# A change to a kernel

A Trainium2 kernel in raw Bass. Each change is traced through the code before it is run; then its result is given, and at the end why.

## The inputs

From the reference program:

~~~python
kernel_name = 'mk_cond_resid_d1_seqx_r8_565f58'
_drawn_inputs = setup_inputs
def setup_inputs(seed: int=0):
    np.random.seed(seed)
    _w = jnp.asarray
    def _rec_inputs():
        import jax
        import jax.numpy as jnp
        _rk = jax.random.key(seed)
        x = -0.0003929 + 0.9999 * jax.random.normal(jax.random.fold_in(_rk, 1), (32, 128, 128), jnp.float32)
        _lenS = 128 - jax.random.randint(jax.random.fold_in(_rk, 7), (32,), 0, max(1, 128 // 4) + 1, jnp.int32)
        _lenS2 = 128 - jax.random.randint(jax.random.fold_in(_rk, 8), (32,), 0, max(1, 128 // 4) + 1, jnp.int32)
        itok_B_0_7 = jax.random.randint(jax.random.fold_in(_rk, 11), (32,), 0, 8, jnp.int32)
        return (x, itok_B_0_7)
    x, itok_B_0_7 = _rec_inputs()
    def _L0_cond_setup():
        import jax, jax.numpy as jnp
        import numpy as np
        B, S, D, F = (32, 64, 128, 512)
        R_COMMON, R_DOMAIN, E = (16, 16, 8)
        ALPHA = 2.0
        def _expert_lora(x, expert_ids, Wa, Wb):
            Ab = Wa[expert_ids]
            Bb = Wb[expert_ids]
            low = jnp.einsum('bsd,brd->bsr', x, Ab)
            return ALPHA * jnp.einsum('bsr,bor->bso', low, Bb)
        key = jax.random.key(seed)
        ks = jax.random.split(key, 12)
        sd = lambda k, shape: jax.random.normal(k, shape, dtype=jnp.float32) * (1.0 / np.sqrt(shape[-1]))
        return {'hidden_states': jax.random.normal(ks[0], (B, S, D), dtype=jnp.float32), 'expert_ids': jax.random.randint(ks[1], (B,), 0, E, dtype=jnp.int32), 'wi': sd(ks[2], (F, D)), 'wo': sd(ks[3], (D, F)), 'common_wi_a': sd(ks[4], (R_COMMON, D)), 'common_wi_b': sd(ks[5], (F, R_COMMON)), 'common_wo_a': sd(ks[6], (R_COMMON, F)), 'common_wo_b': sd(ks[7], (D, R_COMMON)), 'experts_wi_a': sd(ks[8], (E, R_DOMAIN, D)), 'experts_wi_b': sd(ks[9], (F, R_DOMAIN)) * jnp.ones((E, 1, 1)) * 0.0 + sd(ks[9], (E, F, R_DOMAIN)), 'experts_wo_a': sd(ks[10], (E, R_DOMAIN, F)), 'experts_wo_b': sd(ks[11], (E, D, R_DOMAIN))}
    _L0_cond_all = _L0_cond_setup()
    _L0_cond_in = {k: v for k, v in _L0_cond_all.items() if k in ('wi', 'wo', 'common_wi_a', 'common_wi_b', 'common_wo_a', 'common_wo_b', 'experts_wi_a', 'experts_wi_b', 'experts_wo_a', 'experts_wo_b')}
    del _L0_cond_all
    return {'x': x, 'itok_B_0_7': itok_B_0_7, 'L0_cond_wi': _L0_cond_in['wi'], 'L0_cond_wo': _L0_cond_in['wo'], 'L0_cond_common_wi_a': _L0_cond_in['common_wi_a'], 'L0_cond_common_wi_b': _L0_cond_in['common_wi_b'], 'L0_cond_common_wo_a': _L0_cond_in['common_wo_a'], 'L0_cond_common_wo_b': _L0_cond_in['common_wo_b'], 'L0_cond_experts_wi_a': _L0_cond_in['experts_wi_a'], 'L0_cond_experts_wi_b': _L0_cond_in['experts_wi_b'], 'L0_cond_experts_wo_a': _L0_cond_in['experts_wo_a'], 'L0_cond_experts_wo_b': _L0_cond_in['experts_wo_b']}
def setup_inputs(seed=0):
    import zlib
    import numpy as np
    out = dict(_drawn_inputs(seed))
    spreads = {}
    factors = {}
    for name, (base, spread) in spreads.items():
        noise = np.random.default_rng([zlib.crc32(name.encode()), seed]).standard_normal(out[name].shape)
        drawn = base * np.exp(spread * noise) if base else spread * noise
        out[name] = jnp.asarray(drawn.astype(out[name].dtype))
    for name, factor in factors.items():
        out[name] = (out[name] * factor).astype(out[name].dtype)
    return out
~~~

## The kernel

This version passes the check below. Lines that stand in the diff are not repeated here, as marked.

~~~python
import concourse.bass as bass
# ... lines 2 to 19 stand in the diff
    ctx = ExitStack()
    with ctx:
        def sb(name, shape, dt):
            return ctx.enter_context(nc.sbuf_tensor(name, shape, dt))
        def bank(name):
            return ctx.enter_context(nc.psum_tensor(name, [128, 512], F32))
# ... lines 26 to 380 stand in the diff
    import numpy as np
    import concourse.bacc as bacc
    from concourse.bass_utils import run_bass_kernel_spmd
# ... lines 384 to 406 stand in the diff
    }
# ... lines 408 to 414 stand in the diff
~~~

## The check

Each version is built for the chip and then run in the instruction-level simulator with its race detector on. The run must end, and the outputs must be finite and agree with the reference within bounds. A version can fail by a data race, a semaphore race, a deadlock, NaN or inf, wrong values, a read of memory that it has not written, or a refusal by the build. The simulator fills memory that was never written with NaN and refuses most reads of bytes that still belong to an earlier tile. The race detector takes semaphore waits and drains, with what follows from them, as order. Queue order serves between TensorE's matmuls and transposes, except in the row-tile case below; on another engine it does not order a compute instruction's write after an earlier compute instruction's read, whatever the distance. It also counts as data races, when nothing orders them, two engines on one PSUM bank and 32-partition quadrant, reads included; two matmuls from different row tiles of one tiling mode into one bank and quadrant; and two Pool instructions in which different Q7 cores both read or both write the same 16 partitions, the cores being counted from each operand's start partition. A wait on an engine's compute instruction covers its earlier compute instructions. Most reads of SBUF or PSUM bytes last written under another tensor's name are refused, padding included.

## Change 1, to the kernel above

~~~diff
--- before.py
+++ after.py
@@ -2,18 +2,17 @@
 import concourse.mybir as mybir
 B, S, D, F, R, E = 32, 128, 128, 512, 16, 8
 ALPHA = 2.0
-ROWS = 4
-GROUPS = B // ROWS
-PAIRS = ROWS // 2
-TOK = ROWS * S
 CH = F // 128
-BLK = 4 * R
+HALF = E // 2
+STACK = (HALF + 1) * R
+UP_AHEAD = 8
+UP_BANKS = 4
+OUT_PAIRS = B // 2
 EPAIRS = E // 2
 FOLD = 3 * 2 * R
 FOLDS = 2 * CH
-P_WI, P_EA, P_MASK, P_END = 0, F, F + E * R, F + E * R + 4
-C_IA, C_IB, C_OA, C_OB, C_END = 0, D, D + F, D + 2 * F, 2 * D + 2 * F
-def build(nc, x_t, x, ids, packed, common, ei_b, eo_a, eo_b, wo_t, out):
+WARM_UP = 6
+def build(nc, x_t, x, ids, wi_t, up_factors, co, eo_a, eo_b, wo_t, out):
     F32, F32R, I32 = mybir.dt.float32, mybir.dt.float32r, mybir.dt.int32
     ALU, ACT = mybir.AluOpType, mybir.ActivationFunctionType
     from contextlib import ExitStack
@@ -26,355 +25,233 @@
         def sem(name):
             return ctx.enter_context(nc.semaphore(name))
         ids_sb = sb("ids_sb", [1, B], I32)
-        xt_sb = sb("xt_sb", [128, GROUPS, TOK], F32)
-        x_sb = sb("x_sb", [128, 2, GROUPS // 2, ROWS, D], F32)
-        packed_sb = sb("packed_sb", [128, P_END], F32)
-        common_sb = sb("common_sb", [R, C_END], F32)
+        xt_sb = sb("xt_sb", [128, B, S], F32)
+        x_sb = sb("x_sb", [128, B, D], F32)
+        wi_sb = sb("wi_sb", [128, F], F32)
+        up_b = sb("up_b", [STACK, 2, F], F32)
+        up_a = sb("up_a", [STACK, 2, HALF, D], F32)
+        co_sb = sb("co_sb", [R, F + D], F32)
         eo_a_sb = sb("eo_a_sb", [FOLD, EPAIRS, F], F32)
         eo_b_sb = sb("eo_b_sb", [FOLD, EPAIRS, 2, D], F32)
         wo_sb = sb("wo_sb", [128, CH, D], F32)
-        ei_b_raw = sb("ei_b_raw", [128, 2, PAIRS, F], F32)
-        w1 = sb("w1", [128, F], F32)
-        w1_hi = sb("w1_hi", [128, F], F32R)
-        w1_lo = sb("w1_lo", [128, F], F32R)
+        w1 = sb("w1", [128, E, F], F32)
+        w2 = sb("w2", [128, E, CH, D], F32)
         wo_common = sb("wo_common", [128, CH, D], F32)
-        eo_a_hi = sb("eo_a_hi", [FOLD, EPAIRS, F], F32R)
-        eo_b_hi = sb("eo_b_hi", [FOLD, EPAIRS, 2, D], F32R)
         fold_a = sb("fold_a", [FOLD, EPAIRS, F], F32R)
         fold_b = sb("fold_b", [FOLD, EPAIRS, 2, D], F32R)
-        w2 = sb("w2", [128, E, CH, D], F32)
-        ea_blocks = sb("ea_blocks", [128, E, 2, R, 4], F32R)
-        pair_a = sb("pair_a", [128, 2, PAIRS, 2, 2 * BLK], F32R)
-        ei_b_hi = sb("ei_b_hi", [128, PAIRS, F], F32R)
-        pair_b = sb("pair_b", [128, 2, PAIRS, F], F32R)
-        x_hi = sb("x_hi", [128, 2, TOK], F32R)
-        x_lo = sb("x_lo", [128, 2, TOK], F32R)
-        low_hi = sb("low_hi", [128, TOK], F32R)
-        low_blocks = sb("low_blocks", [128, 2, PAIRS, 2, S], F32R)
-        hidden = sb("hidden", [128, 2, CH, TOK], F32)
-        out_sb = sb("out_sb", [128, 2, ROWS, D], F32)
-        up_ps = [bank(f"up_ps{c}") for c in range(CH)]
-        low_ps = bank("low_ps")
+        row_w1 = sb("row_w1", [128, UP_BANKS, F], F32)
+        zeros = sb("zeros", [128, 512], F32R)
+        hidden = sb("hidden", [128, UP_AHEAD, CH, S], F32)
+        out_sb = sb("out_sb", [128, 2, 2, D], F32)
+        up_ps = [bank(f"up_ps{k}") for k in range(UP_BANKS)]
         down_ps = [bank(f"down_ps{p}") for p in range(2)]
-        fold_ps = bank("fold_ps")
-        w2_ps = [down_ps[1], fold_ps, down_ps[0]]
-        ids_in, common_in, packed_in = sem("ids_in"), sem("common_in"), sem("packed_in")
-        x0_in, x1_in, xt_in = sem("x0_in"), sem("x1_in"), sem("xt_in")
-        eo_in, wo_in = sem("eo_in"), sem("wo_in")
-        ei_b_in = [[sem(f"ei_b_in{p}{q}") for q in range(PAIRS)] for p in range(2)]
-        w1_product, wo_product, w2_product = sem("w1_product"), sem("wo_product"), sem("w2_product")
-        low_product = sem("low_product")
+        w2_ps = [bank(f"w2_ps{k}") for k in range(2)]
+        ids_in, wi_in, co_in, wo_in = sem("ids_in"), sem("wi_in"), sem("co_in"), sem("wo_in")
+        up_b_in = [sem(f"up_b_in{h}") for h in range(2)]
+        up_a_in = [sem(f"up_a_in{h}") for h in range(2)]
+        eo_a_in, eo_b_in = sem("eo_a_in"), sem("eo_b_in")
+        xt_first_in, xt_rest_in, x_in = sem("xt_first_in"), sem("xt_rest_in"), sem("x_in")
+        w1_product = sem("w1_product")
+        wo_product = sem("wo_product")
+        w2_product = sem("w2_product")
         up_product = sem("up_product")
         down_product = sem("down_product")
-        w1_hi_made, ea_hi_made, eo_hi_made = sem("w1_hi_made"), sem("ea_hi_made"), sem("eo_hi_made")
-        x_hi_made = sem("x_hi_made")
-        ei_b_hi_made = sem("ei_b_hi_made")
-        low_hi_made = sem("low_hi_made")
+        fold_a_rounded, fold_b_rounded = sem("fold_a_rounded"), sem("fold_b_rounded")
+        first_w1_made = sem("first_w1_made")
         hidden_made = sem("hidden_made")
-        w1_made, w1_lo_made, ea_made = sem("w1_made"), sem("w1_lo_made"), sem("ea_made")
-        wo_common_made, fold_made, w2_made = sem("wo_common_made"), sem("fold_made"), sem("w2_made")
-        x_lo_made = sem("x_lo_made")
-        pair_a_made = sem("pair_a_made")
-        pair_b_made = sem("pair_b_made")
-        low_made = sem("low_made")
+        w1_made = sem("w1_made")
+        wo_common_made = sem("wo_common_made")
+        w2_made = sem("w2_made")
         out_made = sem("out_made")
-        zeroed = sem("zeroed")
-        out_slot = [sem(f"out_slot{p}") for p in range(2)]
-        ea = packed_sb[:, P_EA:P_MASK].rearrange("p (e r) -> p e r", e=E)
-        def minus_one_on(k, rows=slice(0, 128)):
-            return packed_sb[rows, P_MASK + k:P_MASK + k + 1]
-        P1_LOW, B_LOW, FOLD_A_LOW, FOLD_B_LOW = range(4)
+        zeroed, fold_a_made, fold_b_made = sem("zeroed"), sem("fold_a_made"), sem("fold_b_made")
+        row_w1_made = sem("row_w1_made")
+        stored = [sem(f"stored{p}") for p in range(2)]
         block = ctx.enter_context(nc.Block())
         @block.sync
         def _(sp):
-            sp.dma_start(ids_sb[:, :], ids).then_inc(ids_in, 16)
-            sp.dma_start(common_sb[:, :], common).then_inc(common_in, 16)
-            def gather_ei_b(g, p):
-                for r in range(ROWS):
-                    q = r // 2
-                    e = sp.value_load(ids_sb[0:1, bass.ds(g * ROWS + r, 1)], min_val=0, max_val=E - 1)
-                    src = bass.AP(ei_b.tensor, e * (R * F), [[F, R], [0, 4], [1, F]])
-                    at = BLK * (r % 2)
-                    sp.dma_start(ei_b_raw[at:at + BLK, p, q, :], src).then_inc(ei_b_in[p][q], 16)
-            def store(g, p):
-                sp.wait_ge(out_made, g + 1)
-                sp.dma_start(out[:, bass.ds(g, 1), :, :].rearrange("t g r d -> t (g r) d"),
-                             out_sb[:, p, :, :]).then_inc(out_slot[p], 16)
-            sp.wait_ge(ids_in, 16)
-            gather_ei_b(0, 0)
-            gather_ei_b(1, 1)
+            for h in range(2):
+                sp.dma_start(up_b[:, h, :], up_factors[h, :, 0:F]).then_inc(up_b_in[h], 16)
+                sp.dma_start(up_a[:, h, :, :].rearrange("p e d -> p (e d)"),
+                             up_factors[h, :, F:F + HALF * D]).then_inc(up_a_in[h], 16)
+            sp.dma_start(eo_b_sb[:, :, :, :].rearrange("p a e d -> p (a e d)"),
+                         bass.AP(eo_b.tensor, 0, [[0, 3], [EPAIRS * 2 * D, 2 * R], [1, EPAIRS * 2 * D]]))\
+                .then_inc(eo_b_in, 16)
+            sp.dma_start(eo_a_sb[:, :, :].rearrange("p a f -> p (a f)"),
+                         bass.AP(eo_a.tensor, 0, [[0, 3], [EPAIRS * F, 2 * R], [1, EPAIRS * F]]))\
+                .then_inc(eo_a_in, 16)
+            sp.dma_start(xt_sb[:, 0:UP_AHEAD // 2, :], x_t[:, 0:UP_AHEAD // 2, :]).then_inc(xt_first_in, 16)
+            sp.dma_start(wo_sb[:, :, :], wo_t).then_inc(wo_in, 16)
+            sp.dma_start(xt_sb[:, UP_AHEAD // 2:B, :], x_t[:, UP_AHEAD // 2:B, :]).then_inc(xt_rest_in, 16)
+            sp.dma_start(x_sb[:, :, :], x).then_inc(x_in, 16)
+            with sp.Fori(0, OUT_PAIRS // 2) as i:
+                for p in range(2):
+                    n = i * 2 + p
+                    sp.wait_ge(out_made, n + 1)
+                    sp.dma_start(out[:, bass.ds(n, 1), :, :].rearrange("t n r d -> t (n r) d"),
+                                 out_sb[:, p, :, :]).then_inc(stored[p], 16)
             for p in range(2):
-                sp.dma_start(x_sb[:, p, :, :, :], x[:, p, :, :, :]).then_inc(out_slot[p], 16)
-            sp.wait_ge(pair_b_made, PAIRS)
-            gather_ei_b(2, 0)
-            with sp.Fori(0, (GROUPS - 4) // 2) as i:
-                for k in range(2):
-                    g = i * 2 + (k + 3)
-                    sp.wait_ge(pair_b_made, g * PAIRS - PAIRS)
-                    gather_ei_b(g, 1 - k)
-                    store(g - 3, k)
-            sp.wait_ge(pair_b_made, (GROUPS - 2) * PAIRS)
-            gather_ei_b(GROUPS - 1, 1)
-            for g in range(GROUPS - 4, GROUPS):
-                store(g, g % 2)
-            for p in range(2):
-                sp.wait_ge(out_slot[p], 16 + 16 * (GROUPS // 2))
+                sp.wait_ge(stored[p], 16 * (OUT_PAIRS // 2))
         @block.gpsimd
         def _(pool):
-            for raw, src, n in ((eo_a_sb[:, :, :].rearrange("p a f -> p (a f)"), eo_a, EPAIRS * F),
-                                (eo_b_sb[:, :, :, :].rearrange("p a e d -> p (a e d)"), eo_b, EPAIRS * 2 * D)):
-                pool.dma_start(raw, bass.AP(src.tensor, 0, [[n, 2 * R], [0, 3], [1, n]])).then_inc(eo_in, 16)
-            pool.dma_start(wo_sb[:, :, :], wo_t).then_inc(wo_in, 16)
-            pool.memset(ea_blocks[:, :, 1, :, 0:3].bitcast(F32), 0.0).then_inc(zeroed, 1)
-            pool.memset(low_blocks[:, :, :, :, :].bitcast(F32), 0.0).then_inc(zeroed, 1)
-            def gather_ea(g, p):
-                for r in range(ROWS):
-                    e = pool.value_load(ids_sb[0:1, bass.ds(g * ROWS + r, 1)], min_val=0, max_val=E - 1)
-                    pool.tensor_copy(pair_a[:, p, r // 2, :, BLK * (r % 2):BLK * (r % 2) + BLK],
-                                     ea_blocks[:, bass.ds(e, 1), :, :, :].rearrange("p e w r b -> p (e w) (r b)"))\
-                        .then_inc(pair_a_made, 1)
+            pool.memset(zeros[:, :].bitcast(F32), 0.0).then_inc(zeroed, 1)
+            low = slice(2 * 2 * R, 3 * 2 * R)
+            pool.wait_ge(zeroed, 1)
+            pool.wait_ge(fold_b_rounded, 1)
+            pool.tensor_tensor(fold_b[low, :, :, :].rearrange("p a e d -> p (a e d)"),
+                               eo_b_sb[low, :, :, :].rearrange("p a e d -> p (a e d)"),
+                               fold_b[low, :, :, :].rearrange("p a e d -> p (a e d)"), ALU.subtract)\
+                .then_inc(fold_b_made, 1)
+            low = slice(2 * R, 2 * 2 * R)
+            pool.wait_ge(fold_b_made, 1)
+            for h in range(2):
+                cols = slice(h * F // 2, (h + 1) * F // 2)
+                pool.wait_ge(fold_a_rounded, h + 1)
+                pool.tensor_tensor(fold_a[low, :, cols], eo_a_sb[low, :, cols], fold_a[low, :, cols], ALU.subtract)\
+                    .then_inc(fold_a_made, 1)
+            pool.wait_ge(fold_a_made, 2)
             pool.wait_ge(ids_in, 16)
-            pool.wait_ge(zeroed, 2)
-            pool.wait_ge(ea_hi_made, 2)
-            pool.wait_ge(ea_made, 1)
-            gather_ea(0, 0)
-            pool.dma_start(xt_sb[:, 2:GROUPS, :], x_t[:, 2:GROUPS, :]).then_inc(xt_in, 16)
-            gather_ea(1, 1)
-            with pool.Fori(0, (GROUPS - 2) // 2) as i:
-                for k in range(2):
-                    g = i * 2 + (k + 2)
-                    pool.wait_ge(low_product, g - 1)
-                    gather_ea(g, k)
+            pool.wait_ge(w1_made, E)
+            with pool.Fori(1, B // UP_BANKS) as i:
+                for k in range(UP_BANKS):
+                    j = i * UP_BANKS + k
+                    e = pool.value_load(ids_sb[0:1, bass.ds(j, 1)], min_val=0, max_val=E - 1)
+                    pool.wait_ge(up_product, j - UP_BANKS + 1)
+                    pool.tensor_copy(row_w1[:, k, :], w1[:, bass.ds(e, 1), :].rearrange("p e f -> p (e f)"))\
+                        .then_inc(row_w1_made, 1)
         @block.scalar
         def _(act):
-            act.dma_start(packed_sb[:, :], packed).then_inc(packed_in, 16)
-            act.dma_start(xt_sb[:, 0, :], x_t[:, 0, :]).then_inc(x0_in, 16)
-            act.dma_start(xt_sb[:, 1, :], x_t[:, 1, :]).then_inc(x1_in, 16)
-            def split_x(g, p, loaded):
-                if loaded is xt_in:
-                    act.wait_ge(up_product, g * CH - CH)
-                act.wait_ge(loaded, 16)
-                act.activation(x_hi[:, p, :], xt_sb[:, bass.ds(g, 1), :].rearrange("p g t -> p (g t)"),
-                               ACT.Copy).then_inc(x_hi_made, 1)
-            def split_ei_b(g, p, nth, first=False):
-                for q in range(PAIRS):
-                    if not first:
-                        act.wait_ge(pair_b_made, g * PAIRS - PAIRS + q + 1)
-                    act.wait_ge(ei_b_in[p][q], nth * 32)
-                    act.activation(ei_b_hi[:, q, :], ei_b_raw[:, p, q, :], ACT.Copy).then_inc(ei_b_hi_made, 1)
-            def split_low(g, first=False):
-                if not first:
-                    act.wait_ge(low_made, g * 2)
-                act.wait_ge(low_product, g + 1)
-                act.activation(low_hi[:, :], low_ps[:, :], ACT.Copy).then_inc(low_hi_made, 1)
-            def relu(g, p, c):
-                act.wait_ge(up_product, g * CH + c + 1)
-                act.activation(hidden[:, p, c, :], up_ps[c][:, :], ACT.Relu).then_inc(hidden_made, 1)
-            def group(g, p, nth=None, loaded=None, prepare=True):
-                if prepare:
-                    split_x(g + 1, 1 - p, loaded)
-                relu(g, p, 0)
-                relu(g, p, 1)
-                if prepare:
-                    split_ei_b(g + 1, 1 - p, nth)
-                    split_low(g + 1)
-                relu(g, p, 2)
-                relu(g, p, 3)
-            split_x(0, 0, x0_in)
-            act.wait_ge(packed_in, 16)
-            act.activation(ea_blocks[:, :, 0, :, 0:3],
-                           ea.rearrange("p e (r o) -> p e r o", o=1).to_broadcast([128, E, R, 3]),
-                           ACT.Copy, scale=ALPHA).then_inc(ea_hi_made, 1)
-            act.activation(ea_blocks[:, :, 1, :, 3], ea, ACT.Copy, scale=ALPHA).then_inc(ea_hi_made, 1)
-            act.wait_ge(w1_made, 1)
-            act.activation(w1_hi[:, :], w1[:, :], ACT.Copy).then_inc(w1_hi_made, 1)
-            act.wait_ge(eo_in, 32)
-            act.activation(eo_a_hi[:, :, :], eo_a_sb[:, :, :], ACT.Copy).then_inc(eo_hi_made, 1)
-            act.activation(eo_b_hi[:, :, :, :], eo_b_sb[:, :, :, :], ACT.Copy).then_inc(eo_hi_made, 1)
-            split_ei_b(0, 0, 1, first=True)
-            split_low(0, first=True)
-            group(0, 0, 1, x1_in)
-            with act.Fori(0, (GROUPS - 2) // 2) as i:
-                group(i * 2 + 1, 1, i + 2, xt_in)
-                group(i * 2 + 2, 0, i + 2, xt_in)
-            group(GROUPS - 1, 1, prepare=False)
+            act.dma_start(wi_sb[:, :], wi_t).then_inc(wi_in, 16)
+            act.dma_start(ids_sb[:, :], ids).then_inc(ids_in, 16)
+            act.dma_start(co_sb[:, :], co).then_inc(co_in, 16)
+            act.wait_ge(eo_b_in, 16)
+            act.activation(fold_b[:, :, :, :].rearrange("p a e d -> p (a e d)"),
+                           eo_b_sb[:, :, :, :].rearrange("p a e d -> p (a e d)"), ACT.Copy).then_inc(fold_b_rounded, 1)
+            act.wait_ge(eo_a_in, 16)
+            for h in range(2):
+                cols = slice(h * F // 2, (h + 1) * F // 2)
+                act.activation(fold_a[:, :, cols], eo_a_sb[:, :, cols], ACT.Copy).then_inc(fold_a_rounded, 1)
+            act.wait_ge(ids_in, 16)
+            experts = [act.value_load(ids_sb[0:1, j:j + 1], min_val=0, max_val=E - 1) for j in range(UP_BANKS)]
+            act.wait_ge(w1_made, E)
+            for j in range(UP_BANKS):
+                act.activation(row_w1[:, j, :], w1[:, bass.ds(experts[j], 1), :].rearrange("p e f -> p (e f)"),
+                               ACT.Copy).then_inc(first_w1_made, 1)
+            with act.Fori(0, B // UP_AHEAD) as i:
+                for k in range(UP_AHEAD):
+                    act.wait_ge(up_product, i * UP_AHEAD + (k + 1))
+                    act.activation(hidden[:, k, :, :].rearrange("p c t -> p (c t)"), up_ps[k % UP_BANKS][:, :],
+                                   ACT.Relu).then_inc(hidden_made, 1)
         @block.vector
         def _(dve):
-            def low_part_x(g, p):
-                dve.wait_ge(x_hi_made, g + 1)
-                dve.tensor_tensor(x_lo[:, p, :], xt_sb[:, bass.ds(g, 1), :].rearrange("p g t -> p (g t)"),
-                                  x_hi[:, p, :], ALU.subtract).then_inc(x_lo_made, 1)
-            def blocks_b(g, p):
-                for q in range(PAIRS):
-                    dve.wait_ge(ei_b_hi_made, g * PAIRS + q + 1)
-                    dve.scalar_tensor_tensor(out=pair_b[:, p, q, :], in0=ei_b_hi[:, q, :], scalar=minus_one_on(B_LOW),
-                                             in1=ei_b_raw[:, p, q, :], op0=ALU.mult, op1=ALU.add)\
-                        .then_inc(pair_b_made, 1)
-            def blocks_low(g, p):
-                dve.wait_ge(low_hi_made, g + 1)
-                for h in range(2):
-                    at = slice(BLK * h, BLK * h + BLK)
-                    dve.scalar_tensor_tensor(
-                        out=low_blocks[at, p, :, h, :],
-                        in0=low_hi[at, :].rearrange("p (q h t) -> p q h t", q=PAIRS, h=2)[:, :, h, :],
-                        scalar=minus_one_on(P1_LOW, at),
-                        in1=low_ps[at, :].rearrange("p (q h t) -> p q h t", q=PAIRS, h=2)[:, :, h, :],
-                        op0=ALU.mult, op1=ALU.add).then_inc(low_made, 1)
-            def finish(i, p):
-                g = i * 2 + p
-                dve.wait_ge(out_slot[p], i * 16 + 16)
-                dve.wait_ge(down_product, g + 1)
-                dve.tensor_tensor(out_sb[:, p, :, :].rearrange("p r d -> p (r d)"), down_ps[p][:, :],
-                                  x_sb[:, p, bass.ds(i, 1), :, :].rearrange("p i r d -> p (i r d)"), ALU.add)\
-                    .then_inc(out_made, 1)
-            def add_w2(n):
-                c, e = n // 2, n % 2 * 4
-                dve.wait_ge(w2_product, n + 1)
-                dve.scalar_tensor_tensor(
-                    out=w2[:, e:e + 4, c, :], in0=w2_ps[n % 3][:, :].rearrange("p (e d) -> p e d", e=4), scalar=ALPHA,
-                    in1=wo_common[:, c, :].rearrange("p (o d) -> p o d", o=1).to_broadcast([128, 4, D]),
-                    op0=ALU.mult, op1=ALU.add).then_inc(w2_made, 1)
-            def group(g, p, i):
-                low_part_x(g + 1, 1 - p)
-                blocks_b(g + 1, 1 - p)
-                blocks_low(g + 1, 1 - p)
-                finish(i, 1 - p)
-            dve.wait_ge(packed_in, 16)
-            dve.wait_ge(w1_product, 1)
-            dve.scalar_tensor_tensor(out=w1[:, :], in0=fold_ps[:, :], scalar=ALPHA, in1=packed_sb[:, P_WI:P_EA],
-                                     op0=ALU.mult, op1=ALU.add).then_inc(w1_made, 1)
-            low_part_x(0, 0)
-            dve.wait_ge(ea_hi_made, 1)
-            dve.scalar_tensor_tensor(out=ea_blocks[:, :, 0, :, 3], in0=ea, scalar=ALPHA, in1=ea_blocks[:, :, 0, :, 0],
-                                     op0=ALU.mult, op1=ALU.subtract).then_inc(ea_made, 1)
-            dve.wait_ge(w1_hi_made, 1)
-            dve.tensor_tensor(w1_lo[:, :], w1[:, :], w1_hi[:, :], ALU.subtract).then_inc(w1_lo_made, 1)
-            for n, (made, hi, raw, low_rows) in enumerate(((fold_a[:, :, :], eo_a_hi[:, :, :], eo_a_sb[:, :, :], FOLD_A_LOW),
-                                      (fold_b[:, :, :, :], eo_b_hi[:, :, :, :], eo_b_sb[:, :, :, :], FOLD_B_LOW))):
-                dve.wait_ge(eo_hi_made, n + 1)
-                dve.scalar_tensor_tensor(out=made, in0=hi, scalar=minus_one_on(low_rows, slice(0, FOLD)), in1=raw,
-                                         op0=ALU.mult, op1=ALU.add).then_inc(fold_made, 1)
-            blocks_b(0, 0)
-            dve.wait_ge(zeroed, 2)
-            blocks_low(0, 0)
+            def finish(n, p, reused=True):
+                if reused:
+                    dve.wait_ge(stored[p], (n - p) * 8)
+                dve.wait_ge(down_product, n + 1)
+                dve.tensor_tensor(out_sb[:, p, :, :], down_ps[p][:, 0:2 * D].rearrange("p (r d) -> p r d", r=2),
+                                  x_sb[:, bass.ds(n * 2, 2), :], ALU.add).then_inc(out_made, 1)
+            dve.wait_ge(wi_in, 16)
+            for e in range(E):
+                dve.wait_ge(w1_product, e + 1)
+                dve.scalar_tensor_tensor(out=w1[:, e, :], in0=up_ps[e % UP_BANKS][:, :], scalar=ALPHA, in1=wi_sb[:, :],
+                                         op0=ALU.mult, op1=ALU.add).then_inc(w1_made, 1)
             dve.wait_ge(wo_in, 16)
             dve.wait_ge(wo_product, 1)
             dve.scalar_tensor_tensor(out=wo_common[:, :, :].rearrange("p c d -> p (c d)"), in0=down_ps[0][:, :],
                                      scalar=ALPHA, in1=wo_sb[:, :, :].rearrange("p c d -> p (c d)"),
                                      op0=ALU.mult, op1=ALU.add).then_inc(wo_common_made, 1)
             dve.wait_ge(wo_common_made, 1)
-            for n in range(3):
-                add_w2(n)
-            low_part_x(1, 1)
-            blocks_b(1, 1)
-            blocks_low(1, 1)
-            for n in range(3, FOLDS):
-                add_w2(n)
-            with dve.Fori(0, (GROUPS - 2) // 2) as i:
-                group(i * 2 + 1, 1, i)
-                group(i * 2 + 2, 0, i)
-            finish(GROUPS // 2 - 1, 0)
-            finish(GROUPS // 2 - 1, 1)
+            for n in range(FOLDS):
+                c, e = n // 2, n % 2 * 4
+                dve.wait_ge(w2_product, n + 1)
+                dve.scalar_tensor_tensor(
+                    out=w2[:, e:e + 4, c, :], in0=w2_ps[n % 2][:, :].rearrange("p (e d) -> p e d", e=4), scalar=ALPHA,
+                    in1=wo_common[:, c, :].rearrange("p (o d) -> p o d", o=1).to_broadcast([128, 4, D]),
+                    op0=ALU.mult, op1=ALU.add).then_inc(w2_made, 1)
+            dve.wait_ge(x_in, 16)
+            for n in range(2):
+                finish(n, n, reused=False)
+            with dve.Fori(1, OUT_PAIRS // 2) as i:
+                for p in range(2):
+                    finish(i * 2 + p, p)
         @block.tensor
         def _(pe):
+            def expert(j):
+                return pe.value_load(ids_sb[0:1, bass.ds(j, 1)], min_val=0, max_val=E - 1)
+            def up(j, k, first=False):
+                if first:
+                    pe.wait_ge(first_w1_made, j + 1)
+                else:
+                    pe.wait_ge(row_w1_made, j - UP_BANKS + 1)
+                    pe.wait_ge(hidden_made, j - UP_BANKS + 1)
+                for c in range(CH):
+                    last = pe.matmul(up_ps[k][:, c * S:(c + 1) * S],
+                                     row_w1[:, k, c * 128:(c + 1) * 128],
+                                     xt_sb[:, bass.ds(j, 1), :].rearrange("p j t -> p (j t)"), start=True, stop=True)
+                last.then_inc(up_product, 1)
+            def down(j, k, e, out_read=None):
+                p = k // 2 % 2
+                if out_read is not None:
+                    pe.wait_ge(out_made, out_read)
+                pe.wait_ge(hidden_made, j + 1)
+                for c in range(CH):
+                    last = pe.matmul(down_ps[p][:, k % 2 * D:(k % 2 + 1) * D], hidden[:, k, c, :],
+                                     w2[:, bass.ds(e, 1), c, :].rearrange("p e d -> p (e d)"),
+                                     start=(c == 0), stop=(c == CH - 1))
+                if k % 2 == 1:
+                    last.then_inc(down_product, 1)
             def fold_w2(n):
                 if n == 0:
-                    pe.wait_ge(fold_made, 2)
-                elif n == 1:
-                    pe.wait_ge(w1_made, 1)
-                elif n == 2:
-                    pe.wait_ge(wo_common_made, 1)
-                else:
-                    pe.wait_ge(w2_made, n - 2)
+                    pe.wait_ge(fold_b_made, 1)
+                if n % (FOLDS // 2) == 0:
+                    pe.wait_ge(fold_a_made, n // (FOLDS // 2) + 1)
+                if n >= 2:
+                    pe.wait_ge(w2_made, n - 1)
                 for k in range(2):
                     c, pair = n // 2, n % 2 * 2 + k
-                    last = pe.matmul(w2_ps[n % 3][:, k * 2 * D:(k + 1) * 2 * D], fold_a[:, pair, c * 128:(c + 1) * 128],
+                    last = pe.matmul(w2_ps[n % 2][:, k * 2 * D:(k + 1) * 2 * D], fold_a[:, pair, c * 128:(c + 1) * 128],
                                      fold_b[:, pair, :, :].rearrange("p e d -> p (e d)"), start=True, stop=True)
                 last.then_inc(w2_product, 1)
-            def low(g, p, first=False):
-                if not first:
-                    pe.wait_ge(low_made, g * 2)
-                pe.wait_ge(pair_a_made, (g + 1) * ROWS)
-                pe.wait_ge(x_lo_made, g + 1)
-                for q in range(PAIRS):
-                    cols = slice(q * 2 * S, (q + 1) * 2 * S)
-                    pe.matmul(low_ps[:, cols], pair_a[:, p, q, 0, :], x_hi[:, p, cols], start=True, stop=False)
-                    last = pe.matmul(low_ps[:, cols], pair_a[:, p, q, 1, :], x_lo[:, p, cols], start=False, stop=True)
-                last.then_inc(low_product, 1)
-            def up_shared(g, p, c, first=False):
-                if not first:
-                    pe.wait_ge(hidden_made, g * CH - CH + c + 1)
-                cw = slice(c * 128, (c + 1) * 128)
-                pe.matmul(up_ps[c][:, :], w1_hi[:, cw], x_hi[:, p, :], start=True, stop=False)
-                if first and c == 0:
-                    pe.wait_ge(x_lo_made, 1)
-                pe.matmul(up_ps[c][:, :], w1_hi[:, cw], x_lo[:, p, :], start=False, stop=False)
-                if first and c == 0:
-                    pe.wait_ge(w1_lo_made, 1)
-                pe.matmul(up_ps[c][:, :], w1_lo[:, cw], x_hi[:, p, :], start=False, stop=False)
-            def up_expert(g, p, c):
-                if c == 0:
-                    pe.wait_ge(low_made, g * 2 + 2)
-                    pe.wait_ge(pair_b_made, (g + 1) * PAIRS)
-                for q in range(PAIRS):
-                    last = pe.matmul(up_ps[c][:, q * 2 * S:(q + 1) * 2 * S], pair_b[:, p, q, c * 128:(c + 1) * 128],
-                                     low_blocks[:, p, q, :, :].rearrange("p h t -> p (h t)"),
-                                     start=False, stop=(q == PAIRS - 1))
-                last.then_inc(up_product, 1)
-            def down(g, p, r):
-                e = pe.value_load(ids_sb[0:1, bass.ds(g * ROWS + r, 1)], min_val=0, max_val=E - 1)
-                if r == 0:
-                    pe.wait_ge(hidden_made, (g + 1) * CH)
-                for c in range(CH):
-                    last = pe.matmul(down_ps[p][:, r * D:(r + 1) * D], hidden[:, p, c, r * S:(r + 1) * S],
-                                     w2[:, bass.ds(e, 1), c, :].rearrange("p e d -> p (e d)"),
-                                     start=(c == 0), stop=(c == CH - 1))
-                if r == ROWS - 1:
-                    last.then_inc(down_product, 1)
-            def group(g, p, prepare=True):
-                for c in range(CH):
-                    up_shared(g, p, c)
-                    up_expert(g, p, c)
-                if prepare:
-                    low(g + 1, 1 - p)
-                for r in range(ROWS):
-                    down(g - 1, 1 - p, r)
-            pe.wait_ge(common_in, 16)
-            pe.matmul(fold_ps[:, :], common_sb[:, C_IA:C_IB], common_sb[:, C_IB:C_OA], start=True, stop=True)\
-                .then_inc(w1_product, 1)
+            pe.wait_ge(zeroed, 1)
+            for n in range(WARM_UP):
+                pe.matmul(down_ps[0][:, :], zeros[:, 0:128], zeros[:, :], start=True, stop=True)
+            for e in range(E):
+                h = e // HALF
+                if e % HALF == 0:
+                    pe.wait_ge(up_b_in[h], 16)
+                    pe.wait_ge(up_a_in[h], 16)
+                if e >= UP_BANKS:
+                    pe.wait_ge(w1_made, e - UP_BANKS + 1)
+                pe.matmul(up_ps[e % UP_BANKS][:, :], up_a[:, h, e % HALF, :], up_b[:, h, :], start=True, stop=True)\
+                    .then_inc(w1_product, 1)
+            pe.wait_ge(co_in, 16)
             for c in range(CH):
-                last = pe.matmul(down_ps[0][:, c * D:(c + 1) * D], common_sb[:, C_OA + c * 128:C_OA + (c + 1) * 128],
-                                 common_sb[:, C_OB:C_END], start=True, stop=True)
+                last = pe.matmul(down_ps[0][:, c * D:(c + 1) * D], co_sb[:, c * 128:(c + 1) * 128],
+                                 co_sb[:, F:F + D], start=True, stop=True)
             last.then_inc(wo_product, 1)
-            pe.wait_ge(w1_hi_made, 1)
-            pe.wait_ge(x_hi_made, 1)
-            for c in range(CH):
-                up_shared(0, 0, c, first=True)
-            low(0, 0, first=True)
-            for n in range(3):
-                fold_w2(n)
-            for c in range(CH):
-                up_expert(0, 0, c)
-            low(1, 1)
-            folds = [(3, 4), (5, 6), (7,), ()]
-            for c in range(CH):
-                up_shared(1, 1, c)
-                up_expert(1, 1, c)
-                for n in folds[c]:
-                    fold_w2(n)
-            low(2, 0)
             pe.wait_ge(ids_in, 16)
+            experts = [expert(j) for j in range(UP_AHEAD)]
+            pe.wait_ge(xt_first_in, 16)
+            for j in range(UP_AHEAD):
+                if j == UP_AHEAD // 2:
+                    pe.wait_ge(xt_rest_in, 16)
+                up(j, j % UP_BANKS, first=(j < UP_BANKS))
+                if j >= UP_AHEAD // 2:
+                    for n in range((j - UP_AHEAD // 2) * 2, (j - UP_AHEAD // 2) * 2 + 2):
+                        fold_w2(n)
             pe.wait_ge(w2_made, FOLDS)
-            for r in range(ROWS):
-                down(0, 0, r)
-            with pe.Fori(0, (GROUPS - 4) // 2) as i:
-                group(i * 2 + 2, 0)
-                group(i * 2 + 3, 1)
-            group(GROUPS - 2, 0)
-            group(GROUPS - 1, 1, prepare=False)
-            pe.wait_ge(out_made, GROUPS - 2)
-            for r in range(ROWS):
-                down(GROUPS - 1, 1, r)
+            pe.wait_ge(wo_common_made, 1)
+            for j in range(UP_AHEAD - 1):
+                down(j, j, experts[j], out_read=(j // 2 - 1 if j >= 4 and j % 2 == 0 else None))
+            with pe.Fori(1, B // UP_AHEAD) as i:
+                before = expert(i * UP_AHEAD - 1)
+                for k in range(UP_AHEAD):
+                    j = i * UP_AHEAD + k
+                    e = expert(j)
+                    up(j, k % UP_BANKS)
+                    down(j - 1, (k - 1) % UP_AHEAD, before,
+                         out_read=(i * (UP_AHEAD // 2) + (k // 2 - 1) if k % 2 == 1 else None))
+                    before = e
+            down(B - 1, UP_AHEAD - 1, expert(B - 1))
 def kernel(x, itok_B_0_7, L0_cond_wi, L0_cond_wo, L0_cond_common_wi_a, L0_cond_common_wi_b,
            L0_cond_common_wo_a, L0_cond_common_wo_b, L0_cond_experts_wi_a, L0_cond_experts_wi_b,
            L0_cond_experts_wo_a, L0_cond_experts_wo_b):
@@ -384,23 +261,28 @@
     def lay(a):
         return np.ascontiguousarray(a)
     x = np.asarray(x)
-    row = np.arange(128)
-    masks = np.stack([np.where(row % n == k, -1.0, 0.0) for n, k in ((4, 1), (4, 2), (3, 1), (3, 2))], 1)
-    masks = masks.astype(np.float32)
-    ei_a = np.asarray(L0_cond_experts_wi_a).reshape(E * R, D)
+    ei_a = np.asarray(L0_cond_experts_wi_a)
+    up_factors = np.zeros((2, STACK, F + HALF * D), np.float32)
+    for h in range(2):
+        up_factors[h, :HALF * R, :F] = np.asarray(L0_cond_experts_wi_b)[h * HALF:(h + 1) * HALF]\
+            .transpose(0, 2, 1).reshape(HALF * R, F)
+        up_factors[h, HALF * R:, :F] = np.asarray(L0_cond_common_wi_b).T
+        for k in range(HALF):
+            cols = slice(F + k * D, F + (k + 1) * D)
+            up_factors[h, k * R:(k + 1) * R, cols] = ei_a[h * HALF + k]
+            up_factors[h, HALF * R:, cols] = np.asarray(L0_cond_common_wi_a)
     eo_a = np.asarray(L0_cond_experts_wo_a).reshape(EPAIRS, 2, R, F).transpose(1, 2, 0, 3)
     by_pair = np.asarray(L0_cond_experts_wo_b).reshape(EPAIRS, 2, D, R)
     eo_b = np.zeros((2, R, EPAIRS, 2, D), np.float32)
     for k in range(2):
         eo_b[k, :, :, k, :] = by_pair[:, k].transpose(2, 0, 1)
     arrays = {
-        "x_t": lay(x.reshape(B * S, D).T).reshape(D, GROUPS, TOK),
-        "x": lay(x.reshape(GROUPS // 2, 2, ROWS, S, D).transpose(3, 1, 0, 2, 4)),
+        "x_t": lay(x.transpose(2, 0, 1)),
+        "x": lay(x.transpose(1, 0, 2)),
         "ids": lay(np.asarray(itok_B_0_7).reshape(1, B)),
-        "packed": lay(np.concatenate([np.asarray(L0_cond_wi).T, ei_a.T, masks], 1)),
-        "common": lay(np.concatenate([np.asarray(L0_cond_common_wi_a), np.asarray(L0_cond_common_wi_b).T,
-                                      np.asarray(L0_cond_common_wo_a), np.asarray(L0_cond_common_wo_b).T], 1)),
-        "ei_b": lay(np.asarray(L0_cond_experts_wi_b).transpose(0, 2, 1)),
+        "wi_t": lay(np.asarray(L0_cond_wi).T),
+        "up_factors": up_factors,
+        "co": lay(np.concatenate([np.asarray(L0_cond_common_wo_a), np.asarray(L0_cond_common_wo_b).T], 1)),
         "eo_a": lay(eo_a.reshape(2 * R, EPAIRS, F)),
         "eo_b": eo_b.reshape(2 * R, EPAIRS, 2, D),
         "wo_t": lay(np.asarray(L0_cond_wo).T.reshape(CH, 128, D).transpose(1, 0, 2)),
@@ -408,7 +290,7 @@
     nc = bacc.Bacc("TRN2", target_bir_lowering=False, num_devices=1)
     args = [nc.dram_tensor(n, a.shape, mybir.dt.from_np(a.dtype), kind="ExternalInput").ap()
             for n, a in arrays.items()]
-    args.append(nc.dram_tensor("out", (S, GROUPS, ROWS, D), mybir.dt.float32, kind="ExternalOutput").ap())
+    args.append(nc.dram_tensor("out", (S, OUT_PAIRS, 2, D), mybir.dt.float32, kind="ExternalOutput").ap())
     build(nc, *args)
     result = run_bass_kernel_spmd(nc, [arrays], core_ids=[0])
     return lay(result.results[0]["out"].reshape(S, B, D).transpose(1, 0, 2))
~~~

### Trace

1. The diff, in its order.
   - Constants: four-row groups give way to per-row work. `STACK` = 80, `UP_AHEAD` = 8, `UP_BANKS` = 4, `OUT_PAIRS` = 16, `FOLD` = 96, `FOLDS` = 8.
   - Tensors: full `xt_sb`, `x_sb`, `w1` per expert, `row_w1` (4 slots), `hidden` (8 slots), `zeros`. Banks are 4 `up_ps`, 2 `down_ps` and 2 `w2_ps`. The semaphores are new.
   - SP: all large loads, then a store loop.
   - Pool: memset, low parts of `fold_b` and `fold_a`, `row_w1` copies for rows 4 to 31.
   - ACT: three loads, rounding, first four `row_w1`, Relu.
   - DVE: `w1`, `wo_common`, `w2`, `finish`.
   - PE: warm-up, `w1`, common, up, fold, down.
   - Host: `up_factors`, `co`, new layouts and output shape.

2. Space. PSUM uses 4 + 2 + 2 = 8 banks, exactly the eight present. The largest SBUF tensors are five of 16 KiB each (`xt_sb`, `x_sb`, `w1`, `w2`, `hidden`); the rest add about 53 KiB, so roughly 133 KiB, far below 208.

3. Do the host factors give the right `w1`? For expert h*4+k, `up_a` column block k holds its `ei_a` in rows 16k to 16k+15 and common A in rows 64 to 79, zeros elsewhere. `up_b` holds the matching B rows. The 80-row contraction yields expert plus common, and DVE applies `scalar=ALPHA` and adds `wi_sb`. The zeros come from `np.zeros`, so nothing is unwritten.

4. Fold rows. The source AP `[[0, 3], [n, 32], [1, n]]` repeats the 32 rows as three blocks. ACT rounds all 96 rows. Pool replaces `fold_a` rows 32 to 63 and `fold_b` rows 64 to 95 by raw minus rounded. The blocks are hi·hi, lo·hi and hi·lo, the right three terms. Each in-place subtract reads and writes the same element.

5. Are the Pool instructions ordered where different Q7 cores meet one partition block? The memset gives partitions 64 to 79 to core 4, the `fold_b` subtract to core 0; `pool.wait_ge(zeroed, 1)` lies between. `fold_b_made` 1 precedes `fold_a`, whose two halves use the same cores. `pool.wait_ge(fold_a_made, 2)` precedes the 128-partition copies. The Trainium skill warns that consecutive Pool instructions are no barrier between cores; each change of mapping here carries a wait.

6. Is `fold_a` read before its low rows exist? `fold_w2(0)` waits `fold_b_made` 1 and `fold_a_made` 1; n = 0..3 use c = 0, 1, columns 0 to 255, which is half h = 0. n = 4 waits `fold_a_made` 2. Pool waits `fold_a_rounded` h+1, which follows ACT's `eo_a_in` wait. Ordered.

7. `w1` banks: e = 4 waits `w1_made` 1, e = 7 waits 4, so DVE has read the bank. Rows 0 to 3: ACT waits `w1_made` 8 before copying into `row_w1`, and PE waits `first_w1_made` j+1 before overwriting `up_ps[j]`; all DVE reads are finished by then.

8. Warm-up writes `down_ps[0]` with K = 128 and the common product writes it with K = 16. Does the change of K race? Both stationary operands start at partition 0, so the row tile does not change; besides, e = 7 waits `w1_made` 4, hence `w1_product` 4, issued after the warm-up; a wait covers earlier matmuls. The products into `down_ps[0]` have one row tile, and their reader sits behind `wo_product`.

9. `row_w1` reuse. Pool j = 4 waits `up_product` 1, j = 17 waits 14, j = 31 waits 28: up(j-4) has read the slot. PE waits `row_w1_made` j-3, and Pool's increments start at j = 4, so j = 4 needs 1, j = 31 needs 28. Total 28 increments. PE also waits `hidden_made` j-3, so Relu of row j-4 has left the bank.

10. `hidden` reuse: does ACT overwrite slot k while down(j-8) reads it? ACT waits `up_product` j+1. For j = 8, PE issued down(0) to down(6) before up(8). For j = 15, slot 7, down(7) was issued right after up(8). For j = 31, down(23) follows up(24). The wait on up(j) covers each.

11. `down_ps` banks. Row j goes to bank (j//2)%2, half j%2. Pair n must wait until pair n-2 is read, `out_made` n-1. First stretch: j = 4 waits 1, j = 6 waits 2. Loop i = 1, k = 1: row 8, n = 4, waits 4+0-1 = 3. i = 3, k = 7: row 30, n = 15, waits 12+3-1 = 14. Row 7 at k = 0 uses index (0-1)%8 = 7, bank 1, half 1, and raises `down_product` to 4. Pairs 0 and 1 follow `wo_common_made` 1. A new `start` clears only bits of the bank, and the other half's group is finished, so its data stays.

12. `w2_ps`: n = 2 waits `w2_made` 1, n = 7 waits 6. DVE waits `wo_common_made` before reading `wo_common`; PE waits `w2_made` 8 before any down. The expert index n%2*4 plus pair offsets agrees with pair = n%2*2+k.

13. Stores. DVE for n = 2i+p waits `stored[p]` 16i: i = 1 needs 16, i = 7 needs 112. The next DMA on that semaphore is issued after `out_made` n+1, which follows that wait, so increments of two DMAs cannot mix. SP ends at 128 per parity, eight stores each.

14. Could the mutual waits close a cycle? Up(4) needs `row_w1_made` 1 (needing `w1_made` 8, `up_product` 1, and Pool's folds, which need only ACT rounding and loads) and `hidden_made` 1 (up(0)). `fold_w2(2)` needs `w2_made` 1, resting on `wo_product`, issued earlier. Down(4) needs `out_made` 1, from `down_product` 1 at row 1 and `x_in`. In the loop up(8) needs `hidden_made` 5, while eight ups have already been issued. No cycle.

15. Inputs. xt columns 0 to 3 are under `xt_first_in`, the rest under `xt_rest_in` awaited at j = 4. `ids_in` is awaited on ACT, Pool and PE before their `value_load`. `wi_in`, `co_in`, `wo_in` and `x_in` are each awaited by their reader. Pool touches only SBUF operands.

16. Operand forms: F32R outputs from ACT and Pool, and bitcast memset into F32R, leave rounded or zero data for the F32R matmuls; the F32 matmuls pair F32 with F32. The DVE instructions read one PSUM tensor each. Output layout `(S, 16, 2, D)` reshapes to `(S, B, D)` and matches `x` transposed to (S, B, D).

17. Weighing: no fault was found. The riskiest access is ACT overwriting a `hidden` slot that PE reads, closed by `act.wait_ge(up_product, i * UP_AHEAD + (k + 1))` together with PE's issue order. The remaining doubt is the build's view of Pool subtracts on F32R. The forecast is a pass.

Verdict before the run: it passes the check (chance of passing: 86 in 100).

### Result

The version passed the check.

## Why change 1 passed

A near version failed with a data race:

~~~text
RaceCondition: Serialization hazard (Pool instruction with Q7 core 4 writing SBUF partitions 64-79 then Pool instruction with Q7 core 0 writing SBUF partitions 64-79): the earlier instruction is Pool instruction #5 and engine Pool is only synchronized with Pool instructions through #4 when the current instruction issues; two Q7 cores both reading, or both writing, the same 16 SBUF partitions at the same time can corrupt data and hang the Pool engine (seen on trn2 hardware). Make the Pool engine wait for the earlier instruction's completion before it issues the current one.
Earlier instruction:
[cut]
~~~

From that version to this one (the hunks that bear on the fault; 8 others are left out):

~~~diff
--- before.py
+++ after.py
@@ -95,4 +96,5 @@
             pool.memset(zeros[:, :].bitcast(F32), 0.0).then_inc(zeroed, 1)
             low = slice(2 * 2 * R, 3 * 2 * R)
+            pool.wait_ge(zeroed, 1)
             pool.wait_ge(fold_b_rounded, 1)
             pool.tensor_tensor(fold_b[low, :, :, :].rearrange("p a e d -> p (a e d)"),
@@ -106,4 +109,5 @@
                 pool.tensor_tensor(fold_a[low, :, cols], eo_a_sb[low, :, cols], fold_a[low, :, cols], ALU.subtract)\
                     .then_inc(fold_a_made, 1)
+            pool.wait_ge(fold_a_made, 2)
             pool.wait_ge(ids_in, 16)
             pool.wait_ge(w1_made, E)
~~~

The place where it could most easily break is Pool's change of core mapping. `pool.memset(zeros[:, :].bitcast(F32), 0.0)` starts at partition 0, so core 4 writes partitions 64-79. The `fold_b` subtract uses `slice(2 * 2 * R, 3 * 2 * R)`, rows 64 to 95, so core 0 writes 64-79. The memset's increment is `zeroed`, and `pool.wait_ge(zeroed, 1)` holds the subtract back.

The near version lacked that line. Its message, core 4 writing 64-79 then core 0 writing 64-79, fits only this pair among the Pool instructions, so the memset is the earlier instruction, #5; the printed part of the message does not name the operands. `pool.wait_ge(fold_b_rounded, 1)` stood there too, but it follows ACT and a load, and does not cover the memset.

The deciding rule is in the message and the check: two Pool instructions in which different cores both write the same 16 partitions need a wait. The Trainium skill's GPSIMD page says that consecutive Pool instructions are no barrier between cores.

The last mapping change is closed by `pool.wait_ge(fold_a_made, 2)`: the `fold_a` subtracts start at 32, so core 0 writes 32-47, which core 2 writes in the 128-partition `row_w1` copies. A version lacking only this line was not run.

On a chip. No chip run of this version is shown, and a pass in the simulator leaves that open.

The trace in hindsight. The forecast was right. Step 5 decided it: it gave cores 4 and 0 for partitions 64-79 and named the wait between.

Step 14 is false in a detail: Pool's folds "need only ACT rounding and loads". They also wait for Pool's own memset through `pool.wait_ge(zeroed, 1)`, and the `fold_a` ones for `fold_b_made` 1; neither closes a cycle. Step 1's "The semaphores are new" is too broad: `ids_in`, `up_product`, `out_made` and others stand under the same names on both sides of the diff. The recounted numbers stand, among them 28 `row_w1_made` increments, `out_made` 3 and 14, and 128 per `stored` semaphore.

Step 17's open doubt, Pool subtracts on F32R, is settled for build and simulator. No step rested on left-out lines.

To carry over. When work on Pool mixes operands that start at different partitions, compute which core serves each 16-partition block in each instruction, and look for a Pool wait or an explicit drain that covers the earlier instruction wherever the core changes between two reads or two writes of a block.
